# A change to a kernel

A Trainium2 kernel in raw Bass. Each change is traced through the code before it is run; then its result is given, and at the end why.

## The inputs

The reference program's inputs, by name, type and shape:

~~~text
x: float32 [2500, 512]
src: int32 [40000]
dst: int32 [40000]
L0_gnn_W: float32 [512, 512]
L0_gnn_b_w: float32 [512]
L0_gnn_a: float32 [1024]
L0_gnn_b_a: float32 []
L0_ffn_Wg: float32 [512, 8]
L0_ffn_bg: float32 [8]
L0_ffn_W1: float32 [8, 512, 256]
L0_ffn_b1: float32 [8, 256]
L0_ffn_W2: float32 [8, 256, 512]
L0_ffn_b2: float32 [8, 512]
~~~

## The kernel

This version passes the check below. Parts that the changes do not touch are left out, as marked.

~~~python
from contextlib import ExitStack
import concourse.bass as bass
from concourse import mybir
P = 128
F32 = mybir.dt.float32
F32R = mybir.dt.float32r
BF16 = mybir.dt.bfloat16
I32 = mybir.dt.int32
I16 = mybir.dt.int16
ALU = mybir.AluOpType
ACT = mybir.ActivationFunctionType
AX = mybir.AxisListType
EPS = 1e-5
SLOPE = 0.2
FINITE = 3.0e38
def gnn_moe_kernel(nc, x, src, dst, gnn_W, gnn_b_w, gnn_a, gnn_b_a, Wg, bg, W1, b1, W2, b2, out):
    N, D = x.shape
    E = src.shape[0]
    KT = D // P
    NT = -(-N // P)
    LAST = N - (NT - 1) * P
    NTN = NT * P
    CH = -(-E // P)
    CJ = -(-CH // P)
    GC = 2
    RING = 16
    U = 4
    NG = -(-CH // GC)
    GC_LAST = CH - GC * (NG - 1)
    NGR = -(-NG // RING) * RING
    SR = U
    BACK = 2
    HD = D // 2
    HALF = HD + 1
    ROW = 2 * HALF + 2
    ONE, S_SRC = HD, 2 * HALF - 1
    NX, F = W1.shape[0], W1.shape[2]
    HF = F // P
    ITEMS = 2 * NT
    TILES = (2 * N + NX * (P - 1)) // P
    ROUNDS = -(-TILES // 4)
    ROUNDS_MIN = -(-(-(-2 * N // P)) // 4)
    YR = 4
    LAG = YR + 2
    table = nc.dram_tensor("node_table", [NTN, ROW], F32).ap()
    xn_table = nc.dram_tensor("xn_table", [NTN, D], F32).ap()
    result = nc.dram_tensor("result", [NTN + YR * P, D], F32).ap()
    with ExitStack() as ctx:
        def sb(name, shape, dt):
            return ctx.enter_context(nc.sbuf_tensor(name, shape, dt))
        def sem(name):
            return ctx.enter_context(nc.semaphore(name))
# ... lines 53 to 63 left out
        def size(shape, dt):
            n = 1
            for k in shape[1:]:
                n *= k
            return -(-n * (2 if dt in (BF16, I16) else 4) // 32) * 32
        def sg(name, shape, dt, into=None):
            top[0] += size(shape, dt)
            return (into or ctx).enter_context(nc.sbuf_tensor(name, shape, dt))
        def reach(name, end, into=None):
            if end > top[0]:
                sg(name, [P, (end - top[0]) // 4], F32, into)
            assert top[0] <= end
# ... lines 76 to 79 left out
        layer = ctx.enter_context(ExitStack())
        sg("two_slots", [P, 2 * GC, ROW], F32, layer)
        xT = sg("xT", [P, 2, 2, KT, 2 * P], F32R, layer)
        Wb = sg("Wb", [P, 2, KT, D], F32R, layer)
# ... lines 84 to 86 left out
        top[0] = ring
        rows = sg("rows", [P, RING, GC, ROW], F32, first)
        assert layer_end <= top[0]
        before = top[0]
        E1 = sg("E1", [P, 3, GC, P], F32, first)
        E2x = sg("E2x", [P, 3, GC, P], F32, first)
        Wt = sg("Wt", [P, 3, GC, P], F32, first)
        S = sg("S", [P, SR + 1, GC, P], F32, first)
        reach("edges_end", before + 14 * 4 * P * 4, first)
        after = top[0]
        sdst_b = sg("sdst_b", [P, NTN], F32, first)
        lane = sg("lane", [P, SR + 1, GC], F32, first)
        node_id = sg("node_id", [P, NTN], I16, first)
        ba_b = sg("ba_b", [P, 1], F32, first)
        srcT = sg("srcT", [P, NG * GC], I32, first)
        dstT = sg("dstT", [P, NG * GC], F32, first)
        ch_mm = sg("ch_mm", [P, 2, CJ], F32, first)
        window = sg("window", [1, NGR + BACK], I32, first)
# ... lines 105 to 153 left out
        need = sg("need", [1, 4 * ROUNDS], I32)
        gi = sg("gi", [P, YR, 1], I32)
        si = sg("si", [P, YR, 1], I32)
        b1_b = sg("b1_b", [P, NX, F], F32)
        layer = ctx.enter_context(ExitStack())
        second = top[0]
        xn2 = sg("xn2", [P, 2, 2, D], F32, layer)
        xnT = sg("xnT", [P, 2, KT, 2, P], F32, layer)
        layer.close()
        top[0] = second
        b2_b = sg("b2_b", [P, NX, D], F32)
        logT = sg("logT", [NX, 2, 2 * P], F32)
        Wg_sb = sg("Wg_sb", [P, KT, NX], F32)
        bg_c = sg("bg_c", [NX, 1], F32)
        count_i = sg("count_i", [P, P], I32)
        count = sg("count", [P, P], F32)
        count_b = sg("count_b", [P, P], BF16)
        part_i = sg("part_i", [P, 1], I32)
        order_i = sg("order_i", [P, NX], I32)
        order = sg("order", [P, NX], F32)
        order_v = sg("order_v", [P, NT, NX], F32)
        first_i = sg("first_i", [P, 2, NT], I32)
        first_b = sg("first_b", [P, ITEMS], BF16)
        part1 = sg("part1", [P, 1], F32)
        beyond = sg("beyond", [P, 4 * ROUNDS], F32)
        beyond_i = sg("beyond_i", [P, 4 * ROUNDS], I32)
        valid = sg("valid", [P, 2, NT], F32)
        below = sg("below", [P, P], F32)
        all_1 = sg("all_1", [P, P], F32)
        prob = sg("prob", [P, 2, NT], F32)
        score = sg("score", [P, NT, NX], F32)
        pr = sg("pr", [P, NT, NX], F32)
        pick = sg("pick", [P, NT, NX], F32)
        red = sg("red", [P, NT], F32)
        choice = sg("choice", [P, NX, 2, NT], F32)
        rank = sg("rank", [P, NX, ITEMS], F32)
        zeros = sg("zeros", [P, NX * ITEMS], F32)
        per = sg("per", [P, 7, NX], F32)
        per_i = sg("per_i", [P, NX], I32)
        pos = sg("pos", [P, ITEMS], F32)
        pos_i = sg("pos_i", [P, 3, ITEMS], I32)
        pos_f = sg("pos_f", [P, 2, ITEMS], F32)
        prob_b = sg("prob_b", [P, 3, ITEMS], BF16)
        prob_r = sg("prob_r", [P, 2, ITEMS], F32)
        inv = sg("inv", [P, 3, TILES], F32)
        ends = sg("ends", [1, TILES, NX], F32)
        end_n = sg("end_n", [1, TILES], F32)
        begun = sg("begun", [1, 4 * ROUNDS, NX], F32)
        first_tile = sg("first_tile", [1, 4 * ROUNDS], F32)
        turn = sg("turn", [1, YR], I32)
        adds_i = sg("adds_i", [1, 4 * ROUNDS, YR], I32)
        adds_f = sg("adds_f", [1, 4 * ROUNDS, YR], F32)
        place_i = sg("place_i", [1, YR], I32)
        pair = [ctx.enter_context(nc.psum_tensor(f"ps{i}", [P, 2, 512], F32)) for i in range(4)]
        ps = [pair[i // 2][:, i % 2, :] for i in range(8)]
        psT = [[ps[2 * s], ps[2 * s + 1]] for s in range(2)]
        ps_h = [[ps[4], ps[5]], [ps[6], ps[7]]]
        ps_edge = ps_h[1]
        ps_d = [ps[3], ps[2], ps[4], ps[5], ps[7]]
        assert 4 * len(ps_d) - 4 <= NT - 2 and NT <= 4 * len(ps_d)
        ps_agg = pair[0:3]
        ps_E2, ps_id = ps[6][:, 0:GC * P].rearrange("p (c n) -> p c n", c=GC), ps[7][:, 0:P]
        ps_logT = [ps[6], ps[7]]
        ps_logit, ps_sum, ps_inv, ps_share = ps[4], ps[5], ps[6], ps[7]
        ps_lo = [ps[2], ps[3]]
        ps_x, ps_hT, ps_hid, ps_y = ps[0], ps[1], [ps[2], ps[3]], [ps[4], ps[5]]
        def halves(ap):
            return ap.rearrange("p (a d) -> p a d", a=2)
        def x_of(t):
            return x_all[:, bass.ds(t, 1), :].rearrange("p t d -> p (t d)")
        def features(t):
            return acc[:, bass.ds(t, 1), :, 0:HD].rearrange("p t a d -> p (t a) d")
        ld_x = [[sem(f"ld_x{s}{j}") for j in range(2)] for s in range(2)]
        ld_W, ld_edge, ld_par = sem("ld_W"), sem("ld_edge"), sem("ld_par")
        x_pad, pads, ident_ok, ids_ok, zeros_ok = sem("x_pad"), sem("pads"), sem("ident_ok"), sem("ids_ok"), sem("zeros_ok")
        dv = sem("dv_setup")
        W_hi, W_ok, cst_ok, edges_f, edges_ps, edges_ok = (sem(n) for n in (
            "W_hi", "W_ok", "cst_ok", "edges_f", "edges_ps", "edges_ok"))
        mm_ps, win_ok, mm_ok = sem("mm_ps"), sem("win_ok"), sem("mm_ok")
        stats_ok, std_ok, rstd_ok, xn_ok = (sem(n) for n in ("stats_ok", "std_ok", "rstd_ok", "xn_ok"))
        xT_ps, xT_hi, xT_lo = sem("xT_ps"), sem("xT_hi"), sem("xT_lo")
        h_ps, row_ok, d_ps, d_ok = (sem(n) for n in ("h_ps", "row_ok", "d_ps", "d_ok"))
        dot_ok, s_ok, s_dst_ok = sem("dot_ok"), sem("s_ok"), sem("s_dst_ok")
        st_row = [[sem(f"st_row{s}{j}") for j in range(2)] for s in range(2)]
        got = [sem(f"got{r}") for r in range(RING)]
        exp_ok, id_ok = sem("exp_ok"), sem("id_ok")
        max_ok = [sem("max_ok0"), sem("max_ok1")]
        S_ok, agg_ok = sem("S_ok"), sem("agg_ok")
        xexp_ok, xmax_ok, xS_ok, xagg_ok = (sem(n) for n in ("xexp_ok", "xmax_ok", "xS_ok", "xagg_ok"))
        acc_ok, added, xadded = sem("acc_ok"), sem("added"), sem("xadded")
        st_xn = [[sem(f"st_xn_{s}{j}") for j in range(2)] for s in range(2)]
        ld_b = sem("ld_b")
        ld_late, ld_W1 = sem("ld_late"), sem("ld_W1")
        ld_W2 = [sem(f"ld_W2_{e}") for e in range(NX)]
        W2_hi_ok, W2_lo_ps, W2_lo_ok, hidT_lo = sem("W2_hi_ok"), sem("W2_lo_ps"), sem("W2_lo_ok"), sem("hidT_lo")
        minus_ok = sem("minus_ok")
        x1_ok, stats2_ok, aggr2_ok, std2_ok, rstd2_ok, xn2_ok = (sem(n) for n in (
            "x1_ok", "stats2_ok", "aggr2_ok", "std2_ok", "rstd2_ok", "xn2_ok"))
        xnT_ps, xnT_ok, logT_ps, logT_ok, logit_ps = (sem(n) for n in (
            "xnT_ps", "xnT_ok", "logT_ps", "logT_ok", "logit_ps"))
        shift_ok, exp2_ok, cnt_ok, cnt_ps = sem("shift_ok"), sem("exp2_ok"), sem("cnt_ok"), sem("cnt_ps")
        hot_v_ok, hot_ok, hot_p_ok = sem("hot_v_ok"), sem("hot_ok"), sem("hot_p_ok")
        inv_ps, share_ps, src_ok, routed = sem("inv_ps"), sem("share_ps"), sem("src_ok"), sem("routed")
        consts_ok, share_ok = sem("consts_ok"), sem("share_ok")
        st_x1 = sem("st_x1")
        gi_ok, si_ok = sem("gi_ok"), sem("si_ok")
        got_x = [sem(f"got_x{r}") for r in range(YR)]
        put_y = [sem(f"put_y{r}") for r in range(YR)]
        need_ok, add_free = sem("need_ok"), sem("add_free")
        x_ps, x_ok, hid_ps, hid_ok, gelu_ok, hidT_ps, hidT_ok, y_ps, yb_ok, y_ok = (sem(n) for n in (
            "x_ps", "x_ok", "hid_ps", "hid_ok", "gelu_ok", "hidT_ps", "hidT_ok", "y_ps", "yb_ok", "y_ok"))
        st_out = sem("st_out")
        def experts(eng, regs, i):
            eng.load(regs, expert_of[0:1, bass.ds(i, len(regs))])
        def expert_in(eng, reg):
            return nc.s_assert_within(eng.snap(reg), 0, NX - 1,
                                      skip_runtime_bounds_check_because="the table's words are built so")
        def over_steps(eng, step):
            for u in range(4):
                step(u, u % 2)
            with eng.Fori(2, NT // 4 - 1) as i:
                for s in range(2):
                    step(2 * i + s, s)
            for u in range(NT // 2 - 2, NT // 2 + 2):
                step(u, u % 2)
        def over_tiles(eng, regs, step):
            def some(i, n, at):
                if regs:
                    experts(eng, regs[0:n + 1], i)
                for k in range(n):
                    step(at + k, i + k, regs[k + 1] if regs else None, regs[k] if regs else None,
                         (True, at + k >= 1, at + k >= 2))
            some(0, 4, 0)
# ... lines 287 to 292 left out
            for k in range(2):
                step(k, 4 * n_rounds + k, regs[k + 1] if regs else None, regs[k] if regs else None,
                     (False, k == 0, True))
            return n_rounds
        def slot_count(m, r):
            return 16 * (m // YR) + 16 if isinstance(m, int) else 4 * (m - r % YR) + 16
        def rounds_in(eng):
            reg = eng.alloc_register("rounds")
            eng.load([reg], rounds[0:1, 0:1])
            more = nc.s_assert_within(eng.snap(reg) & 7, 0, ROUNDS - ROUNDS_MIN,
                                      skip_runtime_bounds_check_because="so many items there are")
            return eng.snap(more + ROUNDS_MIN)
        def window_words(eng, regs, i, back=0, each=RING):
            eng.load(regs, window[0:1, bass.ds(each * i + BACK - back, len(regs))])
        def field(word, shift, mask, most):
            return nc.s_assert_within((word >> shift) & mask if shift else word & mask, 0, most,
                                      skip_runtime_bounds_check_because="the table's words are built so")
        def tile_in(word):
            return field(word, 0, 31, NT - 1)
        def extra_in(word):
            return field(word, 5, 31, NT - 1)
        def before_in(word):
            return field(word, 10, 4095, NG * NT)
        def tile_of(value):
            return nc.s_assert_within(value, 0, NT - 1, skip_runtime_bounds_check_because="a tile of the window")
        block = ctx.enter_context(nc.Block())
        @block.sync
        def _(sp):
            def load_x(u, s, j):
                if u is not None:
                    tile = x[0:(NT - 1) * P, :].rearrange("(t p) d -> t p d", p=P)[bass.ds(2 * u + j, 1)]
                    sp.dma_start(x_all[:, bass.ds(2 * u + j, 1), :].rearrange("p t d -> p (t d)"),
                                 tile.rearrange("t p d -> (t p) d")).then_inc(ld_x[s][j], 16)
                else:
                    sp.wait_ge(x_pad, 1)
                    sp.dma_start(x_all[0:LAST, NT - 1, :], x[(NT - 1) * P:N, :]).then_inc(ld_x[s][j], 16)
            def store_rows(u, s, i):
                sp.wait_ge(s_ok, u + 1)
                for j in range(2):
                    sp.wait_ge(row_ok, 2 * u + j + 1)
                    sp.dma_start(table[bass.ds((2 * u + j) * P, P), :], rows[:, s, j, :])\
                        .then_inc(st_row[s][j], 16)
# ... lines 335 to 338 left out
            load_x(1, 1, 1)
            full = (CH - 1) * P if E % P else E
            sp.wait_ge(pads, 1)
            for k, e in enumerate((src, dst)):
# ... lines 343 to 353 left out
            def load_ahead(u, s, last=False):
                for j in range(2):
                    sp.wait_ge(xn_ok, 2 * (u - 2) + j + 1)
                    load_x(*((None, s, j) if last and j == 1 else (u, s, j)))
            load_ahead(2, 0)
            with sp.Fori(0, 3) as i:
# ... lines 360 to 370 left out
            def store_xn(u, s):
                for j in range(2):
                    sp.wait_ge(xn2_ok, 2 * u + j + 1)
                    sp.dma_start(xn_table[bass.ds((2 * u + j) * P, P), :], xn2[:, s, j, :]).then_inc(st_xn[s][j], 16)
            def load_W1(e):
                sp.dma_start(W1_e[:, bass.ds(e, 1), :, :].rearrange("p e k f -> p (e k) f"),
                             W1.rearrange("e (k p) f -> p e k f", p=P)[:, bass.ds(e, 1)]
                             .rearrange("p e k f -> p (e k) f")).then_inc(ld_W1, 16)
            def load_W2(e):
                sp.dma_start(W2_e[:, e, :, :], W2[e].rearrange("(k p) d -> p k d", p=P)).then_inc(ld_W2[e], 16)
            def x_step(u, s):
                sp.wait_ge(x1_ok, 2 * u + 2)
                for j in range(2):
                    sp.dma_start(halves(result[bass.ds((2 * u + j) * P, P), :]), features(2 * u + j)).then_inc(st_x1, 16)
                store_xn(u, s)
# ... lines 386 to 412 left out
        def _(pool):
# ... lines 414 to 421 left out
            nc.gpsimd.memset(rows[:, 0:2, :, ROW - 1:ROW], 0.0).then_inc(pads, 1)
            nc.gpsimd.iota(node_id[:, :], pattern=[[1, NTN]], base=0, channel_multiplier=0)
            nc.gpsimd.memset(acc[:, :, :, :], 0.0).then_inc(ids_ok, 1)
            def gather(g):
                if g >= RING - 1:
                    pool.wait_ge(agg_ok, g - RING + 2)
                for c in range(GC if g < NG - 1 else GC_LAST):
                    nc.gpsimd.indirect_dma_start(
                        out=rows[:, g % RING, c, :], out_offset=None, in_=table,
                        in_offset=bass.IndirectOffsetOnAxis(ap=srcT[:, GC * g + c:GC * g + c + 1], axis=0))\
                        .then_inc(got[g % RING], 16)
            pool.wait_ge(edges_ok, 2)
            for s in range(2):
# ... lines 435 to 463 left out
            def copy_gi(i, r):
                nc.gpsimd.tensor_copy(gi[:, r, :], src_row[:, bass.ds(i, 1)]).then_inc(gi_ok, 1)
            def copy_si(i, r):
                nc.gpsimd.tensor_copy(si[:, r, :], dst_row[:, bass.ds(i, 1)]).then_inc(si_ok, 1)
            words = [pool.alloc_register(f"pool_need{k}") for k in range(YR)]
            def needs(i):
                pool.load(words, need[0:1, bass.ds(i, YR)])
            def adds_needed(k):
                word = pool.snap(words[k])
                return [pool.snap((place & 240) + 16) for place in (word << 4, word, word >> 4, word >> 8)]
# ... lines 474 to 476 left out
                def wait_to_add():
                    counts = adds_needed((r - LAG) % YR)
                    pool.wait_ge(y_ok, i - LAG + 1)
                    for k in range(YR):
                        pool.wait_ge(put_y[k], counts[k])
                    pool.sem_inc(add_free, 1)
# ... lines 483 to 534 left out
        def _(pe):
            regs = [pe.alloc_register(f"pe_window{k}") for k in range(RING)]
            pe.wait_ge(ident_ok, 1)
            def edge_columns(k):
                for j in range(CJ):
                    m = pe.transpose(ps_edge[k][:, j * P:(j + 1) * P], edge_f[:, k, j, :], ident[:, :])
                m.then_inc(edges_ps, 1)
            def transposes(u, s):
                for j in range(2):
                    pe.wait_ge(xn_ok, 2 * u + j + 1)
                    for k in range(KT):
                        m = pe.transpose(psT[s][k // 2][:, (k % 2) * 2 * P + j * P:(k % 2) * 2 * P + (j + 1) * P],
                                         xn[:, s, j, k * P:(k + 1) * P], ident[:, :])
                m.then_inc(xT_ps, 1)
# ... lines 549 to 586 left out
            for b in range(len(ps_d)):
                last = b == len(ps_d) - 1
                pe.wait_ge(s_dst_ok, NT // 2 if last else NT // 2 - 1)
                if last:
                    pe.wait_ge(row_ok, NT)
                for t in range(4 * b, min(4 * b + 4, NT)):
                    m = pe.matmul(ps_d[b][:, (t - 4 * b) * P:(t - 4 * b + 1) * P],
                                  s_dst[:, t:t + 1].to_broadcast([P, P]), ident[:, :], start=True, stop=True)
                m.then_inc(d_ps, 1)
            def sums(q, w, r, n=GC):
                for c in range(n):
                    for a in range(2):
                        m = pe.matmul(ps_agg[q][:, a, 0:HALF], S[:, w, c, :], rows[:, r, c, a * HALF:(a + 1) * HALF],
                                      start=(c == 0), stop=(c == n - 1))
                return m
            def group(g, r, i, chunks=GC):
                pe.wait_ge(S_ok, g + 1)
                if not (isinstance(g, int) and g < 2):
                    pe.wait_ge(added, g - 1)
                sums(r % 2, r % SR, r, chunks).then_inc(agg_ok, 1)
                word = pe.snap(regs[r])
                extra = pe.snap(extra_in(word))
                with pe.If(extra > 0):
                    before = pe.snap(before_in(word))
                    with pe.Fori(0, extra) as n:
                        pe.wait_ge(xS_ok, before + n + 2)
                        pe.wait_ge(xadded, before + n + 1)
                        sums(2, SR, r, chunks).then_inc(xagg_ok, 1)
# ... lines 615 to 618 left out
            window_words(pe, regs, 0)
            for r in range(RING):
                group(r, r, 0)
            with pe.Fori(1, NG // RING) as i:
                window_words(pe, regs, i)
                for r in range(RING):
                    group(RING * i + r, r, i)
            window_words(pe, regs, NG // RING)
            for g in range(NG // RING * RING, NG):
                group(g, g % RING, NG // RING, GC if g < NG - 1 else GC_LAST)
            def normal_T(u, s):
                for j in range(2):
                    pe.wait_ge(xn2_ok, 2 * u + j + 1)
                    if j == 0 and not (isinstance(u, int) and u < 2):
                        pe.wait_ge(xnT_ok, u - 1)
                    for k in range(KT):
                        m = pe.transpose(psT[s][j][:, k * P:(k + 1) * P], xn2[:, s, j, k * P:(k + 1) * P], ident[:, :])
                m.then_inc(xnT_ps, 1)
            def logits(u, s):
                pe.wait_ge(xnT_ok, u + 1)
                if not (isinstance(u, int) and u < 2):
                    pe.wait_ge(logT_ok, u - 1)
                for k in range(KT):
                    m = pe.matmul(ps_logT[s][0:NX, 0:2 * P], Wg_sb[:, k, :],
                                  xnT[:, s, k, :, :].rearrange("p j n -> p (j n)"), start=(k == 0), stop=(k == KT - 1))
                m.then_inc(logT_ps, 1)
            def logits_of_nodes(u, s):
                pe.wait_ge(logT_ok, u + 1)
                for j in range(2):
                    m = pe.matmul(ps_logit[:, bass.ds((2 * u + j) * NX, NX)], logT[:, s, j * P:(j + 1) * P],
                                  ident[0:NX, 0:NX], start=True, stop=True)
                m.then_inc(logit_ps, 1)
            def route_step(u, s):
                peeled = isinstance(u, int)
                if not (peeled and u >= NT // 2):
                    normal_T(u, s)
                if not (peeled and (u < 1 or u > NT // 2)):
                    logits(u - 1, 1 - s)
                if not (peeled and u < 2):
                    logits_of_nodes(u - 2, s)
# ... lines 659 to 661 left out
            def W2_low(e):
                pe.wait_ge(W2_hi_ok, e + 1)
                for k in range(HF):
                    if e:
                        pe.wait_ge(W2_lo_ok, HF * (e - 1) + k + 1)
                    pe.matmul(ps_lo[k][:, :], ident[:, :], W2_e[:, e, k, :], start=True, stop=False)
                    pe.matmul(ps_lo[k][:, :], minus_i[:, :], W2_hi[:, e, k, :], start=False, stop=True).then_inc(W2_lo_ps, 1)
# ... lines 669 to 687 left out
            def shares(v):
                pe.wait_ge(hot_p_ok, v + 1)
                for t in range(ITEMS):
                    m = pe.matmul(ps_share[:, 0:TILES], hot_r[:, t, :], hot_p[:, v, t, :],
                                  start=(t == 0 and v == 0), stop=(t == ITEMS - 1 and v == 2))
                if v == 2:
                    m.then_inc(share_ps, 1)
# ... lines 695 to 737 left out
            def tile_count(n, i):
                return 16 * (n // YR + 1) if isinstance(n, int) else 4 * (n - i % YR) + 16
            shares(0)
            pe.wait_ge(routed, 1)
# ... lines 742 to 745 left out
        @block.scalar
        def _(act):
            regs = [act.alloc_register(f"act_window{k}") for k in range(RING)]
            def std_of(u, s):
                act.wait_ge(stats_ok, u + 1)
                nc.scalar.activation(std[:, s, :], mv[:, s, :, 1], ACT.Sqrt, bias=eps[:, :]).then_inc(std_ok, 1)
            def high_xT(u, s):
                act.wait_ge(xT_ps, u + 1)
                if not (isinstance(u, int) and u < 2):
                    act.wait_ge(h_ps, 2 * u - 2)
                for b in range(2):
                    m = nc.scalar.activation(xT[:, s, 0, 2 * b:2 * b + 2, :].rearrange("p k n -> p (k n)"),
                                             psT[s][b][:, :], ACT.Copy)
                m.then_inc(xT_hi, 1)
            def normal(u, s):
                for j in range(2):
                    act.wait_ge(rstd_ok, 4 * u + 4)
                    if not (isinstance(u, int) and u < 2):
                        act.wait_ge(xT_ps, u - 1)
                    nc.scalar.activation(xn[:, s, j, :], x_of(2 * u + j), ACT.Identity, bias=shift[:, s, j:j + 1],
                                         scale=rstd[:, s, j:j + 1]).then_inc(xn_ok, 1)
            std_of(0, 0)
            normal(0, 0)
            act.wait_ge(ld_W, 16)
            nc.scalar.activation(Wb[:, 0, :, :], Wf[:, :, :], ACT.Copy).then_inc(W_hi, 1)
            std_of(1, 1)
            normal(1, 1)
            high_xT(0, 0)
            def scores(u, s, i):
                if not (isinstance(u, int) and u < 2):
                    for j in range(2):
                        act.wait_ge(st_row[s][j], 16 * i)
                act.wait_ge(dot_ok, 4 * u + 4)
                for k, scale in enumerate((1.0, SLOPE)):
                    m = nc.scalar.activation(rows[:, s, 0:2, S_SRC + k:S_SRC + k + 1], s_dot[:, s, 0, :].unsqueeze(2),
                                             ACT.Identity, bias=cst2[:, k:k + 1], scale=scale)
                m.then_inc(s_ok, 1)
                nc.scalar.activation(s_dst[:, bass.ds(2 * u, 2)], s_dot[:, s, 1, :], ACT.Copy).then_inc(s_dst_ok, 1)
            def step(u, s, i, ahead):
                high_xT(u + 1, 1 - s)
                if not (isinstance(u, int) and u < 1):
                    scores(u - 1, 1 - s, i)
                if ahead > 1:
                    std_of(u + 2, s)
                    normal(u + 2, s)
            step(0, 0, 0, 2)
            act.wait_ge(cst_ok, 1)
            step(1, 1, 0, 2)
            step(2, 0, 0, 2)
            with act.Fori(1, NT // 4 - 2) as i:
                step(2 * i + 1, 1, i, 2)
                step(2 * i + 2, 0, i, 2)
            step(NT // 2 - 3, 1, NT // 4 - 2, 2)
            step(NT // 2 - 2, 0, NT // 4 - 2, 1)
            scores(NT // 2 - 2, 0, NT // 4 - 1)
            scores(NT // 2 - 1, 1, NT // 4 - 1)
            for b in range(len(ps_d)):
                act.wait_ge(d_ps, b + 1)
                n = min(4, NT - 4 * b) * P
                nc.scalar.activation(sdst_b[:, 4 * b * P:4 * b * P + n], ps_d[b][:, 0:n], ACT.Copy).then_inc(d_ok, 1)
            def weights(q, r, tile, n=GC):
                low = E2x[:, 0, :, :] if q == 2 else ps_E2
                for k, (e, scale) in enumerate(((E1[:, q, :, :], 1.0), (low, SLOPE))):
                    for c in range(n):
                        bias = rows[:, r, c, S_SRC + k:S_SRC + k + 1]
                        m = nc.scalar.activation(e[:, c, :], sdst_b[:, bass.ds(tile * P, P)], ACT.Exp,
                                                 bias=bias, scale=scale)
                return m
            def extras(r, chunks):
                word = act.snap(regs[r])
                extra = act.snap(extra_in(word))
                with act.If(extra > 0):
                    tile, before = act.snap(tile_in(word)), act.snap(before_in(word))
                    with act.Fori(0, extra) as n:
                        act.wait_ge(xmax_ok, before + n + 1)
                        weights(2, r, tile_of(tile + n + 1), chunks).then_inc(xexp_ok, 1)
            def group(r, i, chunks=GC):
                tile = act.snap(tile_in(act.snap(regs[r])))
                act.wait_ge(max_ok[(r + 1) % 2], RING // 2 * i + (r + 1) // 2 + 1)
                act.wait_ge(got[r], 16 * GC * (i + 1) if chunks == GC else 16 * (GC * i + chunks))
                weights(r % 2, r, tile, chunks).then_inc(exp_ok, 1)
                extras(r, chunks)
            act.wait_ge(d_ok, len(ps_d))
            act.wait_ge(win_ok, 2)
            act.wait_ge(cst_ok, 1)
            nc.scalar.activation(spare[:, 2:3], cst2[:, 0:1], ACT.Exp)
            with act.Fori(0, NG // RING) as i:
                window_words(act, regs, i)
                for r in range(RING):
                    group(r, i)
            window_words(act, regs, NG // RING)
            for r in range(NG % RING):
                group(r, NG // RING, GC if r < NG % RING - 1 else GC_LAST)
            def std2_of(u, s):
                act.wait_ge(aggr2_ok, u + 1)
                nc.scalar.activation(std[:, s, :], mv[:, s, :, 1], ACT.Sqrt, bias=eps[:, :]).then_inc(std2_ok, 1)
            def xn_of(u, s):
                act.wait_ge(rstd2_ok, 2 * u + 2)
                for j in range(2):
                    if not (isinstance(u, int) and u < 2):
                        if j == 0:
                            act.wait_ge(xnT_ps, u - 1)
                        act.wait_ge(st_xn[s][j], 16 * (u // 2) if isinstance(u, int) else u * 8 - 8 * s)
                    nc.scalar.activation(halves(xn2[:, s, j, :]), features(2 * u + j), ACT.Identity,
                                         bias=shift[:, s, j:j + 1], scale=rstd[:, s, j:j + 1]).then_inc(xn2_ok, 1)
            def xnT_of(u, s):
                act.wait_ge(xnT_ps, u + 1)
                if not (isinstance(u, int) and u < 2):
                    act.wait_ge(logT_ps, u - 1)
                for j in range(2):
                    m = nc.scalar.activation(xnT[:, s, :, j, :], psT[s][j].rearrange("p (k n) -> p k n", k=KT), ACT.Copy)
                m.then_inc(xnT_ok, 1)
            def logT_of(u, s):
                act.wait_ge(logT_ps, u + 1)
                if not (isinstance(u, int) and u < 2):
                    act.wait_ge(logit_ps, u - 1)
                nc.scalar.activation(logT[:, s, :], ps_logT[s][0:NX, 0:2 * P], ACT.Identity, bias=bg_c[:, :])\
                    .then_inc(logT_ok, 1)
            def route_step(u, s):
                peeled = isinstance(u, int)
                if not (peeled and u >= NT // 2 - 1):
                    std2_of(u + 1, 1 - s)
                if not (peeled and u >= NT // 2):
                    xn_of(u, s)
                if not (peeled and (u < 1 or u > NT // 2)):
                    xnT_of(u - 1, 1 - s)
                if not (peeled and u < 2):
                    logT_of(u - 2, s)
            act.wait_ge(acc_ok, 1)
            act.wait_ge(ld_late, 16 * 2)
            std2_of(0, 0)
            over_steps(act, route_step)
            act.wait_ge(shift_ok, 1)
            nc.scalar.activation(pr[:, :, :], score[:, :, :], ACT.Exp).then_inc(exp2_ok, 1)
            def share_of(m, r):
                if not (isinstance(m, int) and m < YR):
                    act.wait_ge(put_y[r], slot_count(m, r))
                act.wait_ge(yb_ok, m + 1)
                nc.scalar.activation(y[:, r, :], y_b[:, r % 2, :], ACT.Copy, scale=share[:, bass.ds(m, 1)])\
                    .then_inc(y_ok, 1)
# ... lines 886 to 909 left out
            def W2_low(e):
                for k in range(HF):
                    act.wait_ge(W2_lo_ps, HF * e + k + 1)
                    nc.scalar.activation(W2_e[:, e, k, :].bitcast(F32R), ps_lo[k][:, :], ACT.Copy).then_inc(W2_lo_ok, 1)
# ... lines 914 to 928 left out
        def _(dve):
            regs = [dve.alloc_register(f"dve_window{k}") for k in range(U + BACK)]
            n_dv = [0]
            def link(ins):
                n_dv[0] += 1
                ins.then_inc(dv, 1)
                dve.wait_ge(dv, n_dv[0])
            nc.vector.memset(zero_r[:, :], 0.0)
            for k, count_ in enumerate((max_ok[0], max_ok[1], xmax_ok, xS_ok)):
                nc.vector.memset(start[:, k:k + 1], 0.0).then_inc(count_, 1)
            link(nc.vector.memset(eps[:, :], EPS))
            def normal(u, s):
                for j in range(2):
                    dve.wait_ge(ld_x[s][j], 16 * (u // 2 + 1) if isinstance(u, int) else u * 8 + 16 - 8 * s)
                    nc.vector.bn_stats(stats[:, s, j, :], x_of(2 * u + j)).then_inc(rstd_ok, 1)
                dve.wait_ge(rstd_ok, 4 * u + 2)
                nc.vector.memset(spare[:, s:s + 1], 0.0)
                for j in range(2):
                    m = nc.vector.bn_aggr(mv[:, s, j, :], stats[:, s, j, :])
                m.then_inc(stats_ok, 1)
            def rstd_of(u, s):
                if not (isinstance(u, int) and u < 2):
                    dve.wait_ge(xn_ok, 2 * u - 2)
                dve.wait_ge(std_ok, u + 1)
                nc.vector.reciprocal(rstd[:, s, :], std[:, s, :]).then_inc(rstd_ok, 1)
                dve.wait_ge(rstd_ok, 4 * u + 3)
                nc.vector.scalar_tensor_tensor(out=shift[:, s, :], in0=mv[:, s, :, 0], scalar=-1.0, in1=rstd[:, s, :],
                                               op0=ALU.mult, op1=ALU.mult).then_inc(rstd_ok, 1)
            def low_xT(u, s):
                dve.wait_ge(xT_hi, u + 1)
                for b in range(2):
                    m = nc.vector.tensor_tensor(xT[:, s, 1, 2 * b:2 * b + 2, :].rearrange("p k n -> p (k n)"),
                                                psT[s][b][:, :],
                                                xT[:, s, 0, 2 * b:2 * b + 2, :].rearrange("p k n -> p (k n)").bitcast(F32),
                                                ALU.subtract)
                m.then_inc(xT_lo, 1)
# ... lines 965 to 973 left out
                        dve.wait_ge(s_dst_ok, u - 1)
                    for k in range(2):
                        nc.vector.tensor_tensor_reduce(
                            halves(junk[:, 2 * k + j, :]), halves(rows[:, s, j, 0:2 * HALF])[:, :, 0:HD],
                            halves(a_b[:, 1 - k, :]), 1.0, 0.0, ALU.mult, ALU.add,
                            s_dot[:, s, k, j:j + 1]).then_inc(dot_ok, 1)
            normal(0, 0)
            rstd_of(0, 0)
            normal(1, 1)
            rstd_of(1, 1)
            dve.wait_ge(W_hi, 1)
            nc.vector.tensor_tensor(Wb[:, 1, :, :], Wf[:, :, :], Wb[:, 0, :, :].bitcast(F32), ALU.subtract).then_inc(W_ok, 1)
            low_xT(0, 0)
            dve.wait_ge(ld_par, 48)
            nc.vector.tensor_copy(cst2[:, 0:1], ba_b[:, :])
            nc.vector.tensor_scalar(cst2[:, 1:2], ba_b[:, :], SLOPE, None, ALU.mult).then_inc(cst_ok, 1)
            dve.wait_ge(cst_ok, 1)
            dve.wait_ge(ld_edge, 16 * 6)
            nc.vector.tensor_copy(edge_f[:, :, :, :], edge_i[:, :, :, :]).then_inc(edges_f, 1)
            dve.wait_ge(pads, 2)
            def step(u, s, i, ahead):
                if ahead > 1:
                    normal(u + 2, s)
                if ahead:
                    low_xT(u + 1, 1 - s)
                if ahead > 1:
                    rstd_of(u + 2, s)
                node_rows(u, s, i)
            step(0, 0, 0, 2)
            dve.wait_ge(edges_f, 1)
            for k, column in enumerate((srcT, dstT)):
                dve.wait_ge(edges_ps, k + 1)
                nc.vector.tensor_copy(column[:, :], ps_edge[k][:, 0:NG * GC]).then_inc(edges_ok, 1)
            for k in range(2):
                m = nc.vector.tensor_reduce(ch_mm[:, k, :], edge_f[:, 1, :, :], AX.X, (ALU.min, ALU.max)[k])
            m.then_inc(mm_ok, 1)
            step(1, 1, 0, 2)
            step(2, 0, 1, 2)
            with dve.Fori(1, NT // 4 - 2) as i:
                step(2 * i + 1, 1, i, 2)
                step(2 * i + 2, 0, i + 1, 2)
            step(NT // 2 - 3, 1, NT // 4 - 2, 2)
            step(NT // 2 - 2, 0, NT // 4 - 1, 1)
            step(NT // 2 - 1, 1, NT // 4 - 1, 0)
            dve.wait_ge(mm_ps, 1)
            for k in range(2):
                link(nc.vector.tensor_reduce(win_f[:, k, :],
                                             psT[0][k][0:1, 0:NG * GC].rearrange("o (g c) -> o g c", c=GC),
                                             AX.X, (ALU.min, ALU.max)[k]))
            link(nc.vector.tensor_scalar(win_i[:, :, :], win_f[:, :, :], float(N - 1), None, ALU.min))
            link(nc.vector.tensor_single_scalar(win_i[:, :, :], win_i[:, :, :], 7, ALU.arith_shift_right))
            link(nc.vector.tensor_tensor(win_n[:, 0, :], win_i[:, 1, :], win_i[:, 0, :], ALU.subtract))
            link(nc.vector.tensor_tensor_scan(win_n[:, 1, :], win_n[:, 0, :], zero_r[:, :], 0.0, ALU.add, ALU.add))
            link(nc.vector.memset(win_w[:, :, :], 0.0))
            nc.vector.scalar_tensor_tensor(out=win_w[:, 0, BACK:NG + BACK], in0=win_n[:, 0, :], scalar=32.0,
                                           in1=win_i[:, 0, :], op0=ALU.mult, op1=ALU.add)
            link(nc.vector.tensor_copy(win_w[:, 1, BACK + 1:NG + BACK], win_n[:, 1, 0:NG - 1]))
            nc.vector.scalar_tensor_tensor(out=window[:, :], in0=win_w[:, 1, :], scalar=1024.0, in1=win_w[:, 0, :],
                                           op0=ALU.mult, op1=ALU.add).then_inc(win_ok, 2)
            def largest(q, n=GC):
                return nc.vector.scalar_tensor_tensor(out=Wt[:, q, 0:n, :], in0=E1[:, q, 0:n, :], scalar=FINITE,
                                                      in1=(E2x[:, 0, 0:n, :] if q == 2 else ps_E2[:, 0:n, :]), op0=ALU.min, op1=ALU.max)
            def lanes(w, g, tile):
                return nc.vector.tensor_tensor(lane[:, w, :], dstT[:, bass.ds(GC * g, GC)],
                                               node_id[:, bass.ds(tile * P, 1)].to_broadcast([P, GC]), ALU.subtract)
            def masked(q, w, n=GC):
                for c in range(n):
                    m = nc.vector.scalar_tensor_tensor(
                        out=S[:, w, c, :], in0=ps_id[:, :], scalar=lane[:, w, c:c + 1],
                        in1=Wt[:, q, c, :], op0=ALU.is_equal, op1=ALU.mult)
                return m
            def add(q, tile, count):
                a = acc[:, bass.ds(tile, 1), :, :].rearrange("p t a d -> p (t a) d")
                nc.vector.tensor_tensor(a, a, ps_agg[q][:, :, 0:HALF], ALU.add).then_inc(count, 1)
            def settle(sem_, at):
                dve.wait_ge(sem_, at)
                nc.vector.memset(spare[:, 0:1], 0.0)
            def weigh_extra(g, tile, at, chunks):
                dve.wait_ge(xS_ok, at)
                dve.wait_ge(xexp_ok, at)
                lanes(SR, g, tile)
                largest(2, chunks).then_inc(xmax_ok, 1)
                dve.wait_ge(xmax_ok, at + 1)
                masked(2, SR, chunks).then_inc(xS_ok, 1)
            def add_extra(n_added, tile, at):
                if n_added is not None:
                    dve.wait_ge(added, n_added)
                dve.wait_ge(xagg_ok, at + 1)
                add(2, tile, xadded)
                settle(xadded, at + 1)
            last_tile = dve.alloc_register("last_extra_tile")
            dve.reg_mov(last_tile, 0)
            def extras(g, n_added, word, chunks):
                extra = dve.snap(extra_in(word))
                with dve.If(extra > 0):
                    tile, before = dve.snap(tile_in(word)), dve.snap(before_in(word))
                    add_extra(n_added, tile_of(dve.snap(last_tile)), before)
                    weigh_extra(g, tile_of(tile + 1), before + 1, chunks)
                    with dve.If(extra > 1):
                        with dve.Fori(1, extra) as n:
                            add_extra(n_added, tile_of(tile + n), before + n)
                            weigh_extra(g, tile_of(tile + n + 1), before + n + 1, chunks)
                    dve.reg_mov(last_tile, tile + extra)
            def step_of_group(g, r, i, first=False, chunks=GC):
                word, word_before = dve.snap(regs[r + BACK]), dve.snap(regs[r])
                dve.wait_ge(exp_ok, g + 1)
                if not (first and r < 2):
                    dve.wait_ge(S_ok, g - 1)
                tile = dve.snap(tile_in(word))
                lanes(r % SR, g, tile)
                largest(r % 2, chunks).then_inc(max_ok[r % 2], 1)
                dve.wait_ge(max_ok[r % 2], U // 2 * i + r // 2 + 2)
                masked(r % 2, r % SR, chunks).then_inc(S_ok, 1)
                if not (first and r < 2):
                    add_group(g - 2, r % 2, word_before, first and r < 3)
                extras(g, None if first and r < 2 else g - 1, word, chunks)
            def add_group(g, q, word, first=False):
                if not first:
                    dve.wait_ge(added, g)
                tile = dve.snap(tile_in(word))
                dve.wait_ge(agg_ok, g + 1)
                add(q, tile, added)
            dve.wait_ge(row_ok, NT)
            dve.wait_ge(d_ok, len(ps_d))
            nc.vector.memset(ps_agg[2][:, :, 0:HALF], 0.0).then_inc(xagg_ok, 1)
            dve.wait_ge(win_ok, 2)
            dve.wait_ge(ids_ok, 1)
            nc.vector.tensor_copy(ps_id[:, :], node_id[:, 0:P]).then_inc(id_ok, 1)
            dve.wait_ge(id_ok, 1)
            dve.wait_ge(edges_ok, 2)
            window_words(dve, regs, 0, BACK, U)
            for r in range(U):
                step_of_group(r, r, 0, first=True)
            with dve.Fori(1, NG // U) as i:
                window_words(dve, regs, i, BACK, U)
                for r in range(U):
                    step_of_group(U * i + r, r, i)
            window_words(dve, regs, NG // U, BACK, U)
            for r in range(NG % U):
                step_of_group(NG // U * U + r, r, NG // U, chunks=GC if r < NG % U - 1 else GC_LAST)
            add_group(NG - 2, NG % 2, dve.snap(regs[NG % U + BACK - 2]))
            last_word = dve.snap(regs[NG % U + BACK - 1])
            add_group(NG - 1, (NG - 1) % 2, last_word)
            dve.wait_ge(added, NG)
            add_extra(None, tile_of(dve.snap(last_tile)), before_in(last_word) + extra_in(last_word))
            dve.wait_ge(agg_ok, NG)
            den = acc[:, :, 0, ONE]
            link(nc.vector.tensor_single_scalar(rden[:, :], den, 0.0, ALU.is_equal))
            link(nc.vector.tensor_tensor(rden[:, :], rden[:, :], den, ALU.add))
            link(nc.vector.reciprocal(rden[:, :], rden[:, :]))
            nc.vector.memset(spare[:, 0:1], 0.0).then_inc(acc_ok, 1)
            def x1_of(u, s):
                for j in range(2):
                    a = features(2 * u + j)
                    nc.vector.scalar_tensor_tensor(out=a, in0=a, scalar=rden[:, bass.ds(2 * u + j, 1)],
                                                   in1=halves(x_of(2 * u + j)), op0=ALU.mult, op1=ALU.add).then_inc(x1_ok, 1)
                dve.wait_ge(x1_ok, 2 * u + 2)
                nc.vector.memset(spare[:, 0:1], 0.0)
                for j in range(2):
                    a = features(2 * u + j)
                    m = nc.vector.bn_stats(stats[:, s, j, :], a)
                m.then_inc(stats2_ok, 1)
                if not (isinstance(u, int) and u < 2):
                    dve.wait_ge(rstd2_ok, 2 * u - 2)
                dve.wait_ge(stats2_ok, u + 1)
                nc.vector.memset(spare[:, 1:2], 0.0)
                for j in range(2):
                    m = nc.vector.bn_aggr(mv[:, s, j, :], stats[:, s, j, :])
                m.then_inc(aggr2_ok, 1)
            def normal2(u, s):
                dve.wait_ge(std2_ok, u + 1)
                if not (isinstance(u, int) and u < 2):
                    dve.wait_ge(xn2_ok, 2 * u - 2)
                nc.vector.reciprocal(rstd[:, s, :], std[:, s, :]).then_inc(rstd2_ok, 1)
                dve.wait_ge(rstd2_ok, 2 * u + 1)
                nc.vector.scalar_tensor_tensor(out=shift[:, s, :], in0=mv[:, s, :, 0], scalar=-1.0, in1=rstd[:, s, :],
                                               op0=ALU.mult, op1=ALU.mult).then_inc(rstd2_ok, 1)
            x1_of(0, 0)
            def two_steps(i):
                x1_of(2 * i + 1, 1)
                normal2(2 * i, 0)
                x1_of(2 * i + 2, 0)
                normal2(2 * i + 1, 1)
            two_steps(0)
            with dve.Fori(1, NT // 4 - 1) as i:
                two_steps(i)
            x1_of(NT // 2 - 1, 1)
            normal2(NT // 2 - 2, 0)
            normal2(NT // 2 - 1, 1)
            V = nc.vector
# ... lines 1164 to 1172 left out
            def bc_t(ap):
                return ap.unsqueeze(2).to_broadcast([P, NT, NX])
            dve.wait_ge(logit_ps, NT // 2)
            logit = ps_logit[:, 0:NT * NX].rearrange("p (t e) -> p t e", e=NX)
            link(V.tensor_reduce(red[:, :], logit, AX.X, ALU.max))
            V.tensor_tensor(score[:, :, :], logit, bc_t(red[:, :]), ALU.subtract).then_inc(shift_ok, 1)
            dve.wait_ge(exp2_ok, 1)
# ... lines 1180 to 1182 left out
            for c in range(2):
                chosen = choice[:, :, c, :].rearrange("p e t -> p t e")
                link(V.tensor_reduce(prob[:, c, :], pr[:, :, :], AX.X, ALU.max))
                link(V.tensor_tensor(pick[:, :, :], pr[:, :, :], bc_t(prob[:, c, :]), ALU.is_equal))
                link(V.tensor_tensor(pick[:, :, :], pick[:, :, :], order_v[:, :, :], ALU.mult))
                link(V.tensor_reduce(red[:, :], pick[:, :, :], AX.X, ALU.max))
                link(V.tensor_tensor(chosen, by_order, bc_t(red[:, :]), ALU.is_equal))
                if c == 0:
# ... lines 1191 to 1234 left out
            dve.wait_ge(inv_ps, 1)
            V.tensor_scalar(src_row[:, 0:TILES], ps_inv[:, 0:TILES], -1.0, 0.0, ALU.add, ALU.max).then_inc(src_ok, 1)
            V.tensor_scalar(inv[:, 0, :], ps_inv[:, 0:TILES], -1.0, 0.0, ALU.add, ALU.max)
            link(V.scalar_tensor_tensor(out=inv[:, 1, :], in0=ps_inv[:, 0:TILES], scalar=0.0, in1=beyond[:, 0:TILES],
                                        op0=ALU.is_equal, op1=ALU.mult))
            V.tensor_tensor(dst_row[:, 0:TILES], inv[:, 0, :], inv[:, 1, :], ALU.add)
            link(V.tensor_single_scalar(rounds[:, 1:2], per[0:1, 3, NX - 1:NX], 3.0 - 4 * ROUNDS_MIN, ALU.add))
            V.tensor_single_scalar(rounds[:, 0:1], rounds[:, 1:2], 2, ALU.arith_shift_right)
            V.tensor_single_scalar(expert_of[:, 2:TILES + 2], end_n[:, :], float(NX - 1), ALU.min)
            V.memset(spare[:, 0:1], 0.0).then_inc(routed, 1)
            prob_f = prob[:, :, :].rearrange("p c t -> p (c t)")
# ... lines 1246 to 1250 left out
            def hot_share(v):
                V.tensor_tensor(hot_p[:, v, :, :], hot_t[:, :, :],
                                prob_b[:, v, :].unsqueeze(2).to_broadcast([P, ITEMS, TILES]), ALU.mult)\
                    .then_inc(hot_p_ok, 1)
# ... lines 1255 to 1257 left out
            def shares():
                dve.wait_ge(share_ps, 1)
                V.tensor_copy(share[:, 0:TILES], ps_share[:, 0:TILES]).then_inc(share_ok, 1)
            def tiles_begun():
                starts = per[0:1, 5, :].unsqueeze(1).to_broadcast([1, n_tiles, NX])
                link(V.tensor_tensor(begun[:, :, :], starts,
                                     count[0:1, 0:n_tiles].unsqueeze(2).to_broadcast([1, n_tiles, NX]), ALU.is_le))
                link(V.tensor_tensor(begun[:, :, :], begun[:, :, :], starts, ALU.mult))
                link(V.tensor_reduce(first_tile[:, :], begun[:, :, :], AX.X, ALU.max))
            def adds_to_wait_for():
                link(V.tensor_tensor(adds_i[:, :, :], first_tile[:, :].unsqueeze(2).to_broadcast([1, n_tiles, YR]),
                                     turn[:, :].unsqueeze(1).to_broadcast([1, n_tiles, YR]), ALU.add))
                link(V.tensor_single_scalar(adds_i[:, :, :], adds_i[:, :, :], 2, ALU.arith_shift_right))
                link(V.tensor_tensor(adds_f[:, :, :], adds_i[:, :, :],
                                     place_i[:, :].unsqueeze(1).to_broadcast([1, n_tiles, YR]), ALU.mult))
                link(V.tensor_reduce(first_tile[:, :], adds_f[:, :, :], AX.X, ALU.add))
                V.tensor_copy(need[:, :], first_tile[:, :]).then_inc(need_ok, 1)
# ... lines 1275 to 1303 left out
_INS = ["x", "src", "dst", "L0_gnn_W", "L0_gnn_b_w", "L0_gnn_a", "L0_gnn_b_a", "L0_ffn_Wg", "L0_ffn_bg",
        "L0_ffn_W1", "L0_ffn_b1", "L0_ffn_W2", "L0_ffn_b2"]
def kernel(**inputs):
# ... lines 1307 to 1312 left out
    for name in _INS:
# ... lines 1314 to 1317 left out
        args.append(nc.dram_tensor(f"in_{name}_dram", a.shape, _mybir.dt.from_np(a.dtype), kind="ExternalInput").ap())
    shape = _np.shape(inputs["x"])
    args.append(nc.dram_tensor("out_0_dram", shape, _mybir.dt.float32, kind="ExternalOutput").ap())
# ... lines 1321 to 1324 left out
~~~

## The check

Each version is built for the chip and then run in the instruction-level simulator with its race detector on. The run must end, and the outputs must be finite and agree with the reference within bounds. A version can fail by a data race, a semaphore race, a deadlock, NaN or inf, wrong values, a read of memory that it has not written, or a refusal by the build. The simulator fills memory that was never written with NaN and refuses most reads of bytes that still belong to an earlier tile.

## Change 1, to the kernel above

~~~diff
--- before.py
+++ after.py
@@ -212,7 +212,8 @@
         ps_d = [ps[3], ps[2], ps[4], ps[5], ps[7]]
         assert 4 * len(ps_d) - 4 <= NT - 2 and NT <= 4 * len(ps_d)
         ps_agg = pair[0:3]
-        ps_E2, ps_id = ps[6][:, 0:GC * P].rearrange("p (c n) -> p c n", c=GC), ps[7][:, 0:P]
+        ps_E2 = [ps[6][:, q * GC * P:(q + 1) * GC * P].rearrange("p (c n) -> p c n", c=GC) for q in range(2)]
+        ps_id = ps[7][:, 0:P]
         ps_logT = [ps[6], ps[7]]
         ps_logit, ps_sum, ps_inv, ps_share = ps[4], ps[5], ps[6], ps[7]
         ps_lo = [ps[2], ps[3]]
@@ -804,7 +805,7 @@
                 n = min(4, NT - 4 * b) * P
                 nc.scalar.activation(sdst_b[:, 4 * b * P:4 * b * P + n], ps_d[b][:, 0:n], ACT.Copy).then_inc(d_ok, 1)
             def weights(q, r, tile, n=GC):
-                low = E2x[:, 0, :, :] if q == 2 else ps_E2
+                low = E2x[:, 0, :, :] if q == 2 else ps_E2[q]
                 for k, (e, scale) in enumerate(((E1[:, q, :, :], 1.0), (low, SLOPE))):
                     for c in range(n):
                         bias = rows[:, r, c, S_SRC + k:S_SRC + k + 1]
@@ -821,7 +822,7 @@
                         weights(2, r, tile_of(tile + n + 1), chunks).then_inc(xexp_ok, 1)
             def group(r, i, chunks=GC):
                 tile = act.snap(tile_in(act.snap(regs[r])))
-                act.wait_ge(max_ok[(r + 1) % 2], RING // 2 * i + (r + 1) // 2 + 1)
+                act.wait_ge(max_ok[r % 2], RING // 2 * i + r // 2 + 1)
                 act.wait_ge(got[r], 16 * GC * (i + 1) if chunks == GC else 16 * (GC * i + chunks))
                 weights(r % 2, r, tile, chunks).then_inc(exp_ok, 1)
                 extras(r, chunks)
@@ -1032,7 +1033,7 @@
                                            op0=ALU.mult, op1=ALU.add).then_inc(win_ok, 2)
             def largest(q, n=GC):
                 return nc.vector.scalar_tensor_tensor(out=Wt[:, q, 0:n, :], in0=E1[:, q, 0:n, :], scalar=FINITE,
-                                                      in1=(E2x[:, 0, 0:n, :] if q == 2 else ps_E2[:, 0:n, :]), op0=ALU.min, op1=ALU.max)
+                                                      in1=(E2x[:, 0, 0:n, :] if q == 2 else ps_E2[q][:, 0:n, :]), op0=ALU.min, op1=ALU.max)
             def lanes(w, g, tile):
                 return nc.vector.tensor_tensor(lane[:, w, :], dstT[:, bass.ds(GC * g, GC)],
                                                node_id[:, bass.ds(tile * P, 1)].to_broadcast([P, GC]), ALU.subtract)
~~~

### Trace

1. The hunks in order.
   - `ps_E2` changes from one `[P, 2, 128]` view of `ps[6]` to a list of two: q=0 is columns 0–255, q=1 is columns 256–511. `ps_id` stays at `ps[7][:, 0:P]`.
   - In ScalarE's `weights`, `low` becomes `ps_E2[q]` for q in {0, 1}.
   - In ScalarE's `group`, the wait moves from `max_ok[(r + 1) % 2]` at `(r + 1) // 2 + 1` to `max_ok[r % 2]` at `r // 2 + 1`, plus `RING // 2 * i`.
   - In VectorE's `largest`, `in1` becomes `ps_E2[q][:, 0:n, :]`.

2. Shapes and space. GC=2 and P=128, so each view is 256 fp32, 1024 bytes. Two views take 2048 bytes, exactly the bank `ps[6]`. No allocation is added. ScalarE writes fp32 to PSUM. `largest` has one PSUM input (`in1`) and `E1` from SBUF, which is legal. `weights(2, ...)` and `largest(2, ...)` take the `E2x` branch, so the list is never indexed with 2.

3. Names and first writes. `weights(r % 2, ...)` writes `ps_E2[r % 2]`, and `largest(r % 2, ...)` reads that half after `exp_ok >= g + 1`. The last group, possibly with fewer chunks, uses the same n on both engines. Each read covers bytes written by its own group.

4. Values of the old wait. Each `max_ok` starts at 1 from the `start` memsets, and group g adds 1 to `max_ok[g % 2]`. Old r=1, i=0: `max_ok[0] >= 2`, so group 0's `largest` is complete. Old r=2: `max_ok[1] >= 2`, group 1's is complete. Old r=0, i=1: `max_ok[1] >= 9`, which is 1 plus the eight odd groups 1..15. ScalarE's group g therefore started after `largest` of g-1.

5. Values of the new wait. r=0: `max_ok[0] >= 1`. r=1: `max_ok[1] >= 1`, met by the initial memset alone. r=2: `max_ok[0] >= 2`, group 0. r=0, i=1 (group 16): `max_ok[0] >= 9`, group 14. Last trip, r=15 at i: `8*i + 8`, which is group g-2. So ScalarE now runs one group ahead of VectorE's `largest`.

6. Does this overwrite live bytes? `E1[:, q]` and `ps_E2[q]` are reused after two groups, and group g-2's `largest` is the last reader of both. The bytes are ordered. `Wt` and `S` are written by VectorE and their waits are unchanged.

7. Can a semaphore wait be confused, or a cycle form? Only VectorE increments `max_ok`, in order, and the new wait is weaker than the old one. VectorE's group g still needs `exp_ok >= g + 1`, which ScalarE reaches after group g-2's `largest`. No cycle appears. The `got[r]` wait is untouched: a later gather into slot r still needs `agg_ok`, which follows the `exp_ok` of the slot's reader.

8. Earlier users of bank 6. ScalarE enters the groups after `d_ok >= 5`; the last `d_ps` matmuls waited for `row_ok >= NT`. The projection's use of `ps_h[1]` is over by then as far as the printed waits show; `node_rows` is partly left out. Group 1's early start changes nothing here, since group 0 already wrote this bank under the same wait.

9. Do the two engines meet in bank 6? After ScalarE's group 0 raises `exp_ok` to 1, VectorE issues `lanes` and then `largest(0)`, reading `ps[6]` columns 0–255 on all 128 partitions. ScalarE's group 1 needs only `max_ok[1] >= 1` and `got[1]`. It writes `E1[:, 1]` in two activations, then `ps_E2[1]`, `ps[6]` columns 256–511, on all 128 partitions. No edge orders `largest(0)` and these writes: `max_ok[0]`, which `largest(0)` raises, is next waited on by ScalarE at group 2. The Trainium skill's page on PSUM says two different engines on one bank and 32-partition quadrant collide, disjoint columns included, with wrong reads and mostly dropped writes. The split by columns gives no protection.

10. Is something else holding them apart? ScalarE does two `E1` activations before the PSUM ones, which may delay the first meeting, but that is timing and not an order. If VectorE is behind, for example in `masked`, `add_group` or `extras`, ScalarE's next PSUM write can coincide with `largest`. This holds for every pair g, g+1 through the whole loop, middle trip included (group 16 writing columns 0–255 while `largest(15)` reads 256–511).

11. Weighing. Bytes, shapes, counts and liveness close. What remains is the unordered ScalarE write and VectorE read of bank `ps[6]` in the same quadrants, from groups 0 and 1 on. The forecast is a PSUM bank conflict reported as a race. The only route to a pass is that the check looks at bytes alone or that the timings never coincide.

Verdict before the run: it fails with a data race (chance of passing: 7 in 100).

### Result

The version failed with a data race.

~~~text
PsumBankConflict: PSUM bank conflict (core 0): Activation WRITE(ps3) and the earlier DVE READ(ps3) both use PSUM bank 6, partitions 0-31, and nothing orders them: the earlier instruction is DVE instruction #218 and engine Activation is only synchronized with DVE instructions through #214.
Prior Instruction I-8409 : DVE TensorScalarPtr out=[dt.float32@Wt_set:[[768, 128], [1, 256]]] in=[dt.float32@E1_set:[[768, 128], [1, 256]], 300000000000000000000000000000000000000, dt.float32@ps3_set:[[1024, 128], [1, 256]]] op0=AluOpType.min reverse0=False op1=AluOpType.max reverse1=False apply_transpose=False is_tensor_scalar_addr=False is_scalar_tensor_tensor=True is_tensor_tensor_scan=False negate_second_output=False  update:S[max_ok0]++1
Current Instruction I-5943 : ACT Activation out=[dt.float32@ps3_set+256:[[1024, 128], [1, 128]]] in=[dt.float32@sdst_b_set:R[Activation_tmp_5939][[2560, 128], [1, 128]], dt.float32@rows_set+1546:[[16512, 128], [1, 1]], 0.2, 0] func=ActivationFunctionType.Exp 
  Fil
~~~

## Trying a fix

Step 9: DVE instruction #218 (I-8409) is `largest(0)`; I-5943 is group 1's write at `ps3_set+256`. Activation knows DVE only through #214. The halves need separate banks; bank 7 qualifies once `ps_id`, which `masked` reads there, moves to unused `E2x[:, 1, 0, :]`. The message's end is cut.

~~~diff
--- before.py
+++ after.py
@@ -213,6 +213,6 @@
         assert 4 * len(ps_d) - 4 <= NT - 2 and NT <= 4 * len(ps_d)
         ps_agg = pair[0:3]
-        ps_E2 = [ps[6][:, q * GC * P:(q + 1) * GC * P].rearrange("p (c n) -> p c n", c=GC) for q in range(2)]
-        ps_id = ps[7][:, 0:P]
+        ps_E2 = [ps[6 + q][:, 0:GC * P].rearrange("p (c n) -> p c n", c=GC) for q in range(2)]
+        ps_id = E2x[:, 1, 0, :]
         ps_logT = [ps[6], ps[7]]
         ps_logit, ps_sum, ps_inv, ps_share = ps[4], ps[5], ps[6], ps[7]
~~~

Even groups now use bank 6 and odd groups bank 7; `max_ok[r % 2]` orders each reuse, and `d_ok` covers the earlier users of both. No space or count is added. The new risk is that left-out tensors likely share the bytes of `E2x`: the id copy follows `d_ok` and `row_ok`, which should end their use, and later loads likely wait for the groups' end. A pass is likely. Chance of passing: 85 in 100.

The patched version passed the check.

The run confirms that `ps[6 + q]` with `ps_id` moved to `E2x[:, 1, 0, :]` passes; the patched version was not run on a chip. It cures the fault and adds no wait, so ScalarE still runs one group ahead. It gives up a spare slice of `E2x` and the PSUM copy of the ids. "unused" holds for the printed lines; the forecast guessed at left-out tensors and later loads, and that `d_ok` covers the earlier users of both banks rests partly on left-out `node_rows` lines. No other printed place shows the slip.

## Why change 1 failed

The deciding rule, from the message and the Trainium skill's page on PSUM, goes by bank and 32-partition quadrant, disjoint columns included. In the first kernel the wait on `max_ok[(r + 1) % 2]` held group g's writes until `largest` of g-1 was complete, so one bank was enough.

A chip would be harmed too when the accesses overlap in time: that page gives error 1004 and wrong data for the colliding read. A write that collides only with a read, as here, landed intact in its measurements.

The trace in hindsight. Step 9 decided it. Recounting supports steps 4 and 5: r=0, i=1 gives 9 under both waits, but on `max_ok[1]` (group 15) before and on `max_ok[0]` (group 14) after, and r=15 gives 8i+8, group g-2. One clause of step 9 does not fit this pair: it cites mostly dropped writes, but the page says that a write colliding only with a read landed intact, so `largest`'s read is what would go wrong. The doubt in step 11 about a check of bytes alone is settled, since the columns were disjoint. Its other route, timings that never coincide, is not open either: the message objects that nothing orders the pair. Step 10 goes too far with "every pair": where group g has two or more extras, ScalarE's second pass in `extras` waits for an `xmax_ok` count that VectorE raises only after `largest` of g, so group g+1's writes are ordered there; the reported pair was not. Step 8 rested partly on left-out `node_rows` lines and did not bear on the failure; the patched version, which puts odd groups in bank 7, passed.

To carry over. When a PSUM buffer is doubled and a wait is loosened to let one engine run ahead, check that the halves share no quadrant of one bank, and that whatever else uses the second half's bank and quadrants has moved or is ordered, since disjoint columns of one bank still collide in a quadrant.
